# A change to a kernel

A Trainium2 kernel in raw Bass. Each change is traced through the code before it is run; then its result is given, and at the end why.

## The inputs

From the reference program:

~~~python
kernel_name = 'mk_gnn_resnorm_d1_gnn_r32_0fb87e'
~~~

The reference program's inputs, by name, type and shape:

~~~text
x: float32 [3125, 64]
src: int32 [103125]
dst: int32 [103125]
L0_gnn_l0_Wl: float32 [64, 256]
L0_gnn_l0_bl: float32 [256]
L0_gnn_l0_Wr: float32 [64, 256]
L0_gnn_l0_br: float32 [256]
L0_gnn_l0_att: float32 [4, 64]
L0_gnn_l0_bias: float32 [256]
L0_gnn_l1_Wl: float32 [256, 256]
L0_gnn_l1_bl: float32 [256]
L0_gnn_l1_Wr: float32 [256, 256]
L0_gnn_l1_br: float32 [256]
L0_gnn_l1_att: float32 [4, 64]
L0_gnn_l1_bias: float32 [256]
L0_gnn_l2_Wl: float32 [256, 256]
L0_gnn_l2_bl: float32 [256]
L0_gnn_l2_Wr: float32 [256, 256]
L0_gnn_l2_br: float32 [256]
L0_gnn_l2_att: float32 [4, 64]
L0_gnn_l2_bias: float32 [256]
L0_gnn_l3_Wl: float32 [256, 64]
L0_gnn_l3_bl: float32 [64]
L0_gnn_l3_Wr: float32 [256, 64]
L0_gnn_l3_br: float32 [64]
L0_gnn_l3_att: float32 [1, 64]
L0_gnn_l3_bias: float32 [64]
L0_gnn_ln_w: float32 [64]
L0_gnn_ln_b: float32 [64]
~~~

## The kernel

This version passes the check below. Parts that the changes do not touch are left out, as marked.

~~~python
from contextlib import ExitStack
import concourse.bass as bass
from concourse import mybir
F32 = mybir.dt.float32
BF16 = mybir.dt.bfloat16
I32 = mybir.dt.int32
ALU = mybir.AluOpType
ACT = mybir.ActivationFunctionType
AX = mybir.AxisListType
P = 128
CT = 32
GT = 4
NG = CT // GT
HMAX = 4
# ... lines 15 to 19 left out
PARTS = 3
MG = 7
# ... lines 22 to 31 left out
def program(nc, x, src, dst, layers, ln_w, ln_b, out):
    N, F = x.shape
    E = src.shape[0]
    NB = ceil_div(N, P)
    OT = ceil_div(E, P)
    NC = ceil_div(OT + NB - 1, CT)
    NC += NC % 2
    NT = NC * CT
    TG = ceil_div(NT, P)
    NL = len(layers)
    HS = [lay["att"].shape[0] for lay in layers]
    FS = [h * F for h in HS]
    FP = [max(f, P) for f in FS]
    WR = [FP[l] + HMAX for l in range(NL)]
    WS = [FS[l] + 2 * HS[l] for l in range(NL)]
    KI = [F] + FS[:-1]
# ... lines 48 to 53 stand in the diff
    LASTN = N - (NB - 1) * P
    NPAD = (OT + 1) * P - E
    W_DMAS = [0]
    for l in range(NL):
        W_DMAS.append(W_DMAS[-1] + 16 * (2 * KC[l] + HS[l]))
    W_DMAS = W_DMAS[1:]
    V_DMAS = 16 * 3
    STARTS = [NB * q // MG for q in range(MG + 1)]
    group_of = [q for q in range(MG) for _ in range(STARTS[q], STARTS[q + 1])]
    with ExitStack() as ctx:
        def sb(name, shape, dt=F32):
            return ctx.enter_context(nc.sbuf_tensor(name, shape, dt))
        def sem(name):
            return ctx.enter_context(nc.semaphore(name))
# ... lines 68 to 74 left out
        table = [dram(f"table{l}", (NB * P, WR[l])) for l in range(NL)]
        ring = sb("ring", [P, 2 * CT * WROW])
        acc = sb("acc", [P, NB, WSUM])
        xr_parts = sb("xr_parts", [P, PARTS, NB, FMAX], BF16)
        s_self = sb("s_self", [P, NB, HMAX])
# ... lines 80 to 84 left out
        ones = sb("ones", [P, P])
# ... lines 86 to 90 left out
        pen_f = sb("pen_f", [P, NC, P], BF16)
        pen_b = sb("pen_b", [P, NC, P], BF16)
        chunk_cont = sb("chunk_cont", [1, NC])
        row_pen_f = sb("row_pen_f", [1, NC, CT], BF16)
        row_pen_b = sb("row_pen_b", [1, NC, CT], BF16)
        heads_pen_f = sb("heads_pen_f", [1, HMAX, CT + 1])
        heads_pen_b = sb("heads_pen_b", [1, HMAX, CT])
        carry_pen_f = sb("carry_pen_f", [1, NC, CT], BF16)
        carry_pen_b = sb("carry_pen_b", [1, NC, CT], BF16)
# ... lines 100 to 103 left out
        weighted = sb("weighted", [P, 2, GT, WSUM])
# ... lines 105 to 111 left out
        prob_e = sb("prob_e", [P, 2, CT, HMAX])
        max_e = sb("max_e", [P, 2, CT, HMAX])
        run_in = sb("run_in", [1, HMAX, CT + 1])
        run_row = sb("run_row", [1, HMAX, CT + 1])
        back_row = sb("back_row", [1, HMAX, CT])
        linear = sb("linear", [P, P])
        carry_b = sb("carry_b", [1, HMAX, CT])
        boundary = sb("boundary", [1, 2, HMAX])
        first_hot = sb("first_hot", [1, P])
        carry_col = sb("carry_col", [P, 2 + HMAX])
        rescale = sb("rescale", [P, HMAX])
        bias_out = sb("bias_out", [P, FMAX])
        att_hi = sb("att_hi", [P, FMAX])
        att_lo = sb("att_lo", [P, FMAX])
        att_cols = sb("att_cols", [P, 2, 2 * CT - HMAX])
        node_mask = sb("node_mask", [P, NB])
# ... lines 128 to 133 stand in the diff
        ps_s = ctx.enter_context(nc.psum_tensor("ps_s", [P, 512], F32))
        ps_m = ctx.enter_context(nc.psum_tensor("ps_m", [P, 512], F32))
        ps_o = ctx.enter_context(nc.psum_tensor("ps_o", [P, 2, 512], F32))
        assert 2 * AREA + 4 * FMAX + 8 * NB * HMAX <= 2 * CT * WROW
        spare = ring[:, 2 * AREA:]
        weights = spare[:, 0:4 * FMAX].rearrange("p (k f) -> p k f", k=2)
        small = spare[:, 4 * FMAX:4 * FMAX + 8 * NB * HMAX].rearrange("p (k n) -> p k n", k=8)
        tmp = relu_z[:, :, :, :, :].rearrange("p a t k e -> p (a t k e)").rearrange("p (k f) -> p k f", f=FMAX)
        assert AREA + 4 * FMAX <= CT * WR[0] and max(WR) == WR[0] and (NC - 1) % 2 == 1
        bias_in, bias_rest = (ring[0:PARTS, AREA + k * 2 * FMAX:AREA + (k + 1) * 2 * FMAX] for k in range(2))
        PM_L, PM_F, PM_C, PM_B = P, 2 * P, 3 * P, 3 * P + 2
        PM_PROB, PM_MAX = PM_L, PM_F
# ... lines 146 to 163 left out
        x_in = sem("x_in")
        att_room = sem("att_room")
        vectors_in = sem("vectors_in")
        weights_in = sem("weights_in")
        att_ready = sem("att_ready")
        bias_ready = sem("bias_ready")
        h_ready = sem("h_ready")
        turned = sem("turned")
        turned_out = sem("turned_out")
# ... lines 173 to 186 stand in the diff
        merge_exp = sem("merge_exp")
        merge_weights = sem("merge_weights")
        self_ready = sem("self_ready")
        stat_ready = sem("stat_ready")
        stat_sum = sem("stat_sum")
        x_again_room = sem("x_again_room")
        root_go = sem("root_go")
        root_done = sem("root_done")
        result_ready = sem("result_ready")
# ... lines 196 to 213 left out
        block = ctx.enter_context(nc.Block())
        tile_of, copies = score[0:CT, :], run_bwd[0:CT, 0:P // 2].bitcast(BF16)
        back_in = shifted[0:1, :].rearrange("o (h t) -> o h t", h=HMAX)
        att_new = att_cols[:, :, CT - HMAX:CT]
        def area(which, width):
            o = which * AREA
            return ring[:, o:o + NB * width].rearrange("p (b f) -> p b f", b=NB)
        def turned_in(l):
            return ring[:, AREA:AREA + KC[l] * NB * P].rearrange("p (k n) -> p k n", k=KC[l])
# ... lines 223 to 228 stand in the diff
            v = ring[:, o:o + n]
            return v if dt == F32 else v.bitcast(dt)
        TP = TG * P
        dst_l, dst_f, junk = prep(0, EROW, I32), prep(EROW, EROW), prep(2 * EROW, EROW)
        PR = 3 * EROW
        dst_r, src_r = prep(PR, TP, I32), prep(PR + TP, TP, I32)
        loc_w, valid, key_w, src_w = (prep(PR + k * TP, TP) for k in (2, 3, 4, 5))
        loc_bf = ring[:, PR + 6 * TP:PR + 6 * TP + TP // 2].bitcast(BF16)
# ... lines 237 to 246 left out
        key_t = [ring[:, k * NC * P:(k + 1) * NC * P].rearrange("p (c e) -> p c e", c=NC) for k in range(3)]
        o = 3 * NC * P
# ... lines 249 to 251 left out
        pen_parts = [(pen, c0, min(4, NC - c0)) for pen in (pen_f, pen_b) for c0 in range(0, NC, 4)]
        def rows(l, x2, t, n):
            s = (x2 * CT + t) * WR[l]
            return ring[:, s:s + n * WR[l]].rearrange("p (t w) -> p t w", t=n)
# ... lines 256 to 261 left out
        def edge_phase(eng, l, run):
            b = l * NC
            for c, scores, softmax, old, new in ((b, True, False, False, False), (b + 1, True, True, False, True)):
                run((None, c), scores, softmax, slots((None, c), old, new))
            for k in range(2, NC):
                run((None, b + k), True, True, slots((None, b + k), True, True))
            for c, scores, softmax, old, new in ((b + NC, False, True, True, True), (b + NC + 1, False, False, True, False)):
# ... lines 269 to 278 left out
        def local(l, c, a, b):
            return lin(shift(c, -l * NC), a, b)
        def at_least(eng, s, value):
            if not isinstance(value, int) or value > 0:
                eng.wait_ge(s, value)
# ... lines 284 to 286 left out
        def _(sp):
# ... lines 288 to 321 left out
            def load_vectors(l):
                lay = layers[l]
                for q, name in enumerate(("bl", "br")):
                    sp.dma_start(bias_in[:, q * FS[l]:(q + 1) * FS[l]], broadcast(lay[name], PARTS)).then_inc(vectors_in, 16)
                sp.dma_start(att_hi[:, 0:FS[l]], broadcast(lay["att"].rearrange("h f -> (h f)"))).then_inc(vectors_in, 16)
            def load_weights(l):
                lay = layers[l]
                if l > 0:
                    sp.wait_ge(prepared, l * NC * NG)
                for q, name in enumerate(("Wl", "Wr")):
                    for k in range(KC[l]):
                        sp.dma_start(weights[0:KP[l], k, q * FS[l]:(q + 1) * FS[l]],
                                     lay[name][k * P:k * P + KP[l], :]).then_inc(weights_in, 16)
                with nc.allow_non_contiguous_dma(reason="a column of attention weights"):
                    for h in range(HS[l]):
                        a = h * F % P
                        sp.dma_start(att_new[a:a + F, h * F // P, h:h + 1],
                                     lay["att"][h, :].rearrange("(f o) -> f o", o=1)).then_inc(weights_in, 16)
            def local_destinations(l, c, j):
                at_least(sp, oht_ready, lin(c, NG // 2, j - 1))
                sp.dma_start(locbc[:, j % 2, :],
                             loc_d[bass.ds(local(l, c, CT, j * 2 * GT), 2 * GT), :]
                             .rearrange("t e -> (t e)").rearrange("(o f) -> o f", o=1).partition_broadcast(P)[:, 0, :]
                             ).then_inc(loc_in[j % 2], 16)
            sp.wait_ge(att_room, 1)
            load_vectors(0)
            for l in range(NL):
# ... lines 349 to 355 stand in the diff
                if l == 0:
                    local_destinations(0, (None, 0), 0)
                for c in range(2):
                    for j in range(1, NG // 2 + 1):
                        local_destinations(l, (None, l * NC + c), j)
                for k in range(2, NC):
                    for j in range(1, NG // 2 + 1):
                        local_destinations(l, (None, l * NC + k), j)
                sp.wait_ge(prepared, (l + 1) * NC * NG - NG)
                if l < NL - 1:
                    load_vectors(l + 1)
                sp.dma_start(area(0, WR[l]), table[l].rearrange("(b p) f -> p b f", p=P)).then_inc(table_again, 16)
# ... lines 368 to 373 left out
            sp.dma_start(out[0:(NB - 1) * P, :].rearrange("(b p) f -> p b f", p=P),
                         area(1, F)[:, 0:NB - 1, :]).then_inc(result_out, 16)
            sp.dma_start(out[(NB - 1) * P:N, :], area(1, F)[0:LASTN, NB - 1, :]).then_inc(result_out, 16)
            sp.wait_ge(result_out, 32)
        @block.gpsimd
        def _(pool):
            n = [0]
            def link(ins):
                n[0] += 1
                ins.then_inc(pool_own, 1)
                pool.wait_ge(pool_own, n[0])
# ... lines 385 to 391 left out
            pool.iota(tile_of.rearrange("t (k g h) -> t k g h", k=GT, g=NG), pattern=[[1, GT], [GT, NG], [0, HMAX]],
                      base=0, channel_multiplier=0, allow_small_or_imprecise_dtypes=True)
            pool.memset(ones[:, :], 1.0)
            pool.memset(ones_rows[:, :], 1.0)
# ... lines 396 to 408 left out
            def gather(l, c, first):
# ... lines 410 to 412 left out
                for g in range(NG):
                    at_least(pool, prepared, lin(c, NG, g + 1 - 2 * NG))
# ... lines 415 to 420 left out
            def node_phase(l):
                fs = FS[l]
                pool.wait_ge(vectors_in, V_DMAS * (l + 1))
                pool.tensor_scalar(att_lo[:, 0:fs], att_hi[:, 0:fs], SLOPE_ATT, None, ALU.mult)
                link(pool.tensor_copy(bias_part[:, 0, 0:2 * fs], bias_in[:, 0:2 * fs]))
                pool.tensor_scalar(att_hi[:, 0:fs], att_hi[:, 0:fs], 1.0 - SLOPE_ATT, None, ALU.mult)
                link(pool.tensor_tensor(bias_rest[:, 0:2 * fs], bias_in[:, 0:2 * fs], bias_part[:, 0, 0:2 * fs], ALU.subtract))
                link(pool.tensor_copy(bias_part[:, 1, 0:2 * fs], bias_rest[:, 0:2 * fs]))
                link(pool.tensor_tensor(bias_rest[:, 0:2 * fs], bias_rest[:, 0:2 * fs], bias_part[:, 1, 0:2 * fs], ALU.subtract))
                pool.tensor_scalar(bias_rest[:, 0:2 * fs], bias_rest[:, 0:2 * fs], ident[0:PARTS, 2:3], None, ALU.mult)
                link(pool.tensor_scalar(bias_part[:, 0, 0:2 * fs], bias_part[:, 0, 0:2 * fs], ident[0:PARTS, 0:1], None, ALU.mult))
                link(pool.tensor_scalar(bias_part[:, 1, 0:2 * fs], bias_part[:, 1, 0:2 * fs], ident[0:PARTS, 1:2], None, ALU.mult))
                link(pool.tensor_tensor(bias_part[:, 0, 0:2 * fs], bias_part[:, 0, 0:2 * fs], bias_part[:, 1, 0:2 * fs], ALU.add))
                link(pool.tensor_tensor(bias_rows[:, 0:2 * fs], bias_part[:, 0, 0:2 * fs], bias_rest[:, 0:2 * fs], ALU.add))
                pool.wait_ge(weights_in, W_DMAS[l])
                hh = HS[l]
                if hh < HMAX:
# ... lines 438 to 473 stand in the diff
                    gather(l, (None, l * NC + k), False)
            for q in range(MG):
                merge(NL - 1, q)
        @block.scalar
        def _(act):
            def relu(l, c, g):
                v = lin(c, NG, g)
                act.wait_ge(z_ready, lin(c, NG, g + 1))
                at_least(act, scored, lin(c, NG, g - 1))
                nk = FP[l] // P
                act.activation(relu_z[:, g % 2, :, 0:nk, :],
                               ps_z[:, g % 2, :, :].rearrange("p a b -> p (a b)")[:, 0:GT * nk * P]
                               .rearrange("p (t k e) -> p t k e", t=GT, k=nk), ACT.Relu).then_inc(relu_ready, 1)
            def linear_part(l, c):
                act.activation(linear[:, :].rearrange("p (k g h) -> p k g h", k=GT, g=NG),
                               rows(l, par(c), 0, CT)[:, :, FP[l]:FP[l] + HMAX].rearrange("p (g k) h -> p k g h", k=GT),
                               ACT.Copy).then_inc(linear_ready, 1)
# ... lines 491 to 494 left out
            def per_edge(l, c):
                act.wait_ge(sm_p, lin(c, SP_, 3))
                for d, o in ((prob_e, PM_PROB), (max_e, PM_MAX)):
                    act.activation(d[:, par(c), :, :].rearrange("p (g k) h -> p k g h", k=GT),
                                   ps_m[:, o:o + P].rearrange("p (k g h) -> p k g h", k=GT, g=NG),
                                   ACT.Copy).then_inc(sm_a, 1)
            def row_penalties(l, c):
                at_least(act, sm_v, lin(c, SV, 8 - SV))
                for d, v in ((heads_pen_f[:, :, 1:CT + 1], row_pen_f), (heads_pen_b[:, :, :], row_pen_b)):
                    ins = act.activation(d, v[:, bass.ds(local(l, c, 1, 0), 1), :].broadcast_to([1, HMAX, CT]), ACT.Copy)
                ins.then_inc(row_pen, 1)
            def weight_columns(l, c, g):
                h = HS[l]
                w = weighted[:, g % 2, :, :]
                act.wait_ge(sm_a, lin(c, SA, 4))
                at_least(act, summed, lin(c, CT, GT * (g - 1)))
                t = slice(g * GT, (g + 1) * GT)
                act.activation(w[:, :, 0:h * (F + 1)].rearrange("p t (h f) -> p t h f", h=h)[:, :, :, F],
                               prob_e[:, par(c), t, 0:h], ACT.Copy)
                act.activation(w[:, :, h * (F + 1):h * (F + 2)], max_e[:, par(c), t, 0:h],
                               ACT.Copy).then_inc(columns, 1)
# ... lines 516 to 531 left out
            def pen_copies():
                for j, (pen, c0, n) in enumerate(pen_parts):
                    act.wait_ge(pens_copied, j + 1)
                    act.activation(pen[:, c0:c0 + n, :], ps_z[:, j // 2 % 2, j % 2, 0:n * P].rearrange("p (c e) -> p c e", c=n),
                                   ACT.Copy).then_inc(pens_ready, 1)
            act.wait_ge(lists_ready, 1)
            for l in range(NL):
                for b in range(NB + 2):
                    if b < NB:
                        act.wait_ge(turned, l * NB + b + 1)
                        act.activation(turned_in(l)[0:KP[l], :, b * P:(b + 1) * P],
                                       ps_z[0:KP[l], b % 4 // 2, b % 2, 0:KC[l] * P].rearrange("p (k n) -> p k n", k=KC[l]),
                                       ACT.Copy).then_inc(turned_out, 1)
# ... lines 545 to 554 stand in the diff
                act.wait_ge(merge_ready, l + 1)
                for k in (2, 3):
                    ins = act.activation(small[:, k, :], small[:, k, :], ACT.Exp)
                ins.then_inc(merge_exp, 1)
            for q, v in enumerate((tiny[:, 3:4], small[:, 2, 0:NB])):
                act.wait_ge(root_go, q + 1)
                act.activation(y_root(q), v, ACT.Sqrt).then_inc(root_done, 1)
        @block.tensor
        def _(pe):
            pe.wait_ge(const_ready, 2)
            pe.wait_ge(counts_ready, 1)
            pe.matmul(ps_m[:, 0:NB - 1], ones[0:EDIV, :], cnt[0:EDIV, :], start=True, stop=True).then_inc(counts_sum, 1)
            pe.wait_ge(keys_ready, 1)
            for g in range(TG):
                if g >= 2:
                    pe.wait_ge(taken, g - 1)
                for k, w in enumerate((loc_w, src_w)):
                    ins = pe.transpose(ps_o[:, g % 2, k * P:(k + 1) * P], w[:, g * P:(g + 1) * P], ident[:, :])
                ins.then_inc(prep_turned, 1)
            def z_tile(l, c, g, k, blk):
                x2, nk = par(c), FP[l] // P
                z = ps_z[:, g % 2, :, :].rearrange("p a b -> p (a b)")
# ... lines 577 to 585 left out
                for q in range(nk):
                    for r in range(PARTS):
                        ins = pe.matmul(zk[q], xr_parts[:, r, bass.ds(blk, 1), q * P:(q + 1) * P].rearrange("p b f -> p (b f)"),
                                        oht[:, g // 2 % 2, (g % 2 * GT + k) * P:(g % 2 * GT + k + 1) * P],
                                        start=False, stop=(r == PARTS - 1 and q == nk - 1))
                if k == GT - 1:
                    ins.then_inc(z_ready, 1)
            def scores_of_group(l, c, g):
                hh, nk = HS[l], FP[l] // P
                if g == 0 and not (c[0] is None and c[1] == l * NC):
                    pe.wait_ge(sm_v, lin(shift(c, -1), SV, 1))
                pe.wait_ge(relu_ready, lin(c, NG, g + 1))
                for q in range(nk):
                    for k in range(GT):
                        ins = pe.matmul(ps_s[k * CT:(k + 1) * CT, 0:P], att_cols[:, q, CT - HMAX * (g + 1):2 * CT - HMAX * (g + 1)],
                                        relu_z[:, g % 2, k, q, :], start=(g == 0 and q == 0), stop=False)
                if g == NG - 1:
                    pe.wait_ge(linear_ready, lin(c, 1, 1))
                    ins = pe.matmul(ps_s[:, 0:P], linear[:, :], ident[:, :], start=False, stop=True)
                ins.then_inc(scored, 1)
            def softmax(l, c, step):
                pe.wait_ge(sm_v, lin(c, SV, (3, 14, 20)[step]))
                if step == 0:
                    at_least(pe, sm_a, lin(c, SA, 0))
                    pe.transpose(ps_m[0:1, PM_L:PM_L + P], run_fwd[:, P - 1:P], ident[:, :])
                    ins = pe.transpose(ps_m[0:1, PM_F:PM_F + P], run_bwd[:, 0:1], ident[:, :])
                elif step == 1:
                    for q, v in enumerate((run_fwd[0:1, :], run_bwd[0:1, :])):
                        pe.matmul(ps_m[:, PM_C + q:PM_C + q + 1], v,
                                  ones[0:1, 0:1], start=True, stop=True)
                    ins = pe.matmul(ps_m[:, PM_B:PM_B + HMAX], first_hot[:, :], boundary[:, 1, :], start=True, stop=True)
                else:
                    pe.wait_ge(sm_a, lin(c, SA, 1))
                    pe.transpose(ps_m[:, PM_PROB:PM_PROB + P], prob_t[:, :], ident[:, :])
                    ins = pe.transpose(ps_m[:, PM_MAX:PM_MAX + P], max_last[:, :], ident[:, :])
                ins.then_inc(sm_p, 1)
            def sum_tile(l, c, g, k):
# ... lines 623 to 625 left out
                at_least(pe, flushed, lin(c, CT, g * GT + k - 1))
                pe.matmul(ps_o[:, k % 2, 0:WS[l]], oh[:, g % 2, k, :], weighted[:, g % 2, k, 0:WS[l]],
                          start=True, stop=True).then_inc(summed, 1)
            def run_chunk(l):
                def run(c, scores, soft, plan):
                    for g, _, sums, _ in plan:
# ... lines 632 to 634 left out
                        for k in range(GT):
                            if scores:
                                z_tile(l, c, g, k, blks[k])
                            if sums:
                                sum_tile(l, *sums, k)
# ... lines 640 to 643 left out
                return run
            def total(q):
                pe.wait_ge(stat_ready, q + 1)
                pe.matmul(ps_m[:, q:q + 1], ones[:, :], tiny[:, q:q + 1], start=True, stop=True).then_inc(stat_sum, 1)
            for l in range(NL):
                if l == 0:
                    pe.wait_ge(x_in, 32)
                pe.wait_ge(att_ready, l + 1)
                for b in range(NB + 1):
# ... lines 653 to 659 stand in the diff
                        ins.then_inc(turned, 1)
                    if b == 0:
                        pe.wait_ge(taken, TG)
                        continue
# ... lines 664 to 675 stand in the diff
                        if j < 4:
                            pe.wait_ge(turned_out, NB)
                        else:
                            pe.wait_ge(pens_ready, j - 3)
                        pe.matmul(ps_z[:, j // 2 % 2, j % 2, 0:n * P], copies,
                                  pen[0:CT, c0:c0 + n, :].rearrange("t c e -> t (c e)"), start=True, stop=True
                                  ).then_inc(pens_copied, 1)
                    pe.wait_ge(pens_ready, len(pen_parts))
                edge_phase(pe, l, run_chunk(l))
            total(0)
            total(1)
        @block.vector
        def _(dve):
            n = [0]
            def link(ins):
                n[0] += 1
                ins.then_inc(dve_own, 1)
                dve.wait_ge(dve_own, n[0])
            dve.memset(acc[:, :, :], 0.0)
# ... lines 695 to 702 left out
            dve.sem_inc(h_ready, MG)
            dve.wait_ge(dst_in, 16)
            link(dve.tensor_copy(dst_f[0:EDIV, :], dst_l[0:EDIV, :]))
            for b in range(1, NB):
                link(dve.tensor_scalar(junk[0:EDIV, :], dst_f[0:EDIV, :], float(b * P), None, ALU.is_lt))
                link(dve.tensor_reduce(cnt[0:EDIV, b - 1:b], junk[0:EDIV, :], AX.X, ALU.add))
# ... lines 709 to 716 left out
            link(dve.tensor_tensor_scan(cmod, cdelta, czero, 0.0, ALU.add, ALU.add))
            link(dve.tensor_tensor(cfloor, cfloor, cmod, ALU.add))
# ... lines 719 to 722 left out
            def wide(v):
                return v.unsqueeze(1).broadcast_to([P, TG, NB - 1])
            link(dve.tensor_tensor(ge3, tile_no[:, :].unsqueeze(2).broadcast_to([P, TG, NB - 1]), wide(cfloor), ALU.is_ge))
            link(dve.tensor_tensor(ged3, ge3, wide(cdelta), ALU.mult))
            link(dve.tensor_reduce(blk_f, ge3, AX.X, ALU.add))
            link(dve.tensor_reduce(run_f, ged3, AX.X, ALU.add))
            link(dve.tensor_tensor(run_f, tile_no[:, :], run_f, ALU.subtract))
# ... lines 730 to 735 left out
            link(dve.tensor_tensor(loc3, dst3, blk128.unsqueeze(2).broadcast_to([P, TG, P]), ALU.subtract))
# ... lines 737 to 739 left out
            link(dve.tensor_scalar(key_w, dst_r, 1.0, None, ALU.add))
            link(dve.tensor_tensor(key_w, key_w, valid, ALU.mult))
            link(dve.tensor_scalar(loc_w, loc_w, 1.0, None, ALU.add))
            link(dve.tensor_tensor(loc_w, loc_w, valid, ALU.mult))
            link(dve.tensor_scalar(loc_w, loc_w, -1.0, None, ALU.add))
# ... lines 745 to 759 left out
            def penalty(o, v):
                link(dve.tensor_scalar(o, v, -1.0, BIG, ALU.add, ALU.mult))
# ... lines 762 to 773 left out
            def node_phase(l):
                hh, fs = HS[l], FS[l]
                if l > 0:
                    merge_weights_of(l - 1)
                    merge(l - 1, 0)
                tab = area(0, WR[l])
                if FP[l] > fs:
                    dve.memset(xr_parts[:, :, :, fs:FP[l]], 0.0)
# ... lines 782 to 818 stand in the diff
                dve.tensor_scalar(oht[:, j % 2, :], locbc[:, j % 2, :], iota_col[:, 0:1], None,
                                  ALU.is_equal).then_inc(oht_ready, 1)
            def softmax(l, c, step):
                def done(k):
                    dve.wait_ge(sm_v, lin(c, SV, k))
                hh = HS[l]
                cl = local(l, c, 1, 0)
                def of_chunk(v):
# ... lines 827 to 835 left out
                if step == 0:
# ... lines 837 to 839 left out
                    dve.tensor_tensor_scan(run_fwd[:, :], flat(of_chunk(pen_f)), score[:, :], -BIG,
                                           ALU.add, ALU.max).then_inc(sm_v, 1)
                    dve.tensor_tensor_scan(run_bwd[:, ::-1], flat(of_chunk(pen_b)), score[:, ::-1],
                                           -BIG, ALU.add, ALU.max).then_inc(sm_v, 1)
                elif step == 1:
# ... lines 845 to 850 left out
                    dve.tensor_tensor_scan(run_row[:, :, :].rearrange("o h t -> o (h t)"),
                                           heads_pen_f[:, :, :].rearrange("o h t -> o (h t)"),
                                           run_in[:, :, :].rearrange("o h t -> o (h t)"), -BIG,
                                           ALU.add, ALU.max).then_inc(sm_v, 1)
                    done(6)
                    dve.tensor_tensor_scan(back_row[:, :, :].rearrange("o h t -> o (h t)")[:, ::-1],
                                           heads_pen_b[:, :, :].rearrange("o h t -> o (h t)")[:, ::-1],
                                           back_in[:, :, :].rearrange("o h t -> o (h t)")[:, ::-1], -BIG,
                                           ALU.add, ALU.max).then_inc(sm_v, 1)
                    done(7)
                    dve.tensor_tensor(placed(run_fwd), tiles(run_row, 0, CT),
                                      of_chunk(carry_pen_f).broadcast_to([1, HMAX, CT]).rearrange("o h (g k) -> o h g k", k=GT),
                                      ALU.add).then_inc(sm_v, 1)
                    done(8)
                    dve.tensor_tensor(carry_b[:, :, 0:CT - 1], back_row[:, :, 1:CT],
                                      of_chunk(carry_pen_b)[:, :, 0:CT - 1].broadcast_to([1, HMAX, CT - 1]),
                                      ALU.add).then_inc(sm_v, 1)
                    dve.tensor_tensor(boundary[:, 0, :], run_in[:, :, 0], back_row[:, :, 0],
                                      ALU.subtract).then_inc(sm_v, 1)
# ... lines 870 to 876 left out
                else:
                    dve.wait_ge(sm_p, lin(c, SP_, 2))
                    dve.tensor_copy(carry_col[:, :], ps_m[:, PM_C:PM_B + HMAX]).then_inc(sm_v, 1)
                    done(15)
                    dve.tensor_tensor_scan(run_fwd[:, :], flat(of_chunk(pen_f)), score[:, :], carry_col[:, 0:1],
                                           ALU.add, ALU.max).then_inc(sm_v, 1)
                    dve.tensor_tensor_scan(run_bwd[:, ::-1], flat(of_chunk(pen_b)), score[:, ::-1],
                                           carry_col[:, 1:2], ALU.add, ALU.max).then_inc(sm_v, 1)
# ... lines 885 to 887 left out
                    dve.tensor_tensor(shifted[:, :], score[:, :], edge_max[:, :], ALU.subtract).then_inc(sm_v, 1)
                    dve.scalar_tensor_tensor(out=max_last[:, ::-1], in0=flat(of_chunk(pen_b)), scalar=-1.0 / BIG,
                                             in1=edge_max[:, ::-1], op0=ALU.mult, op1=ALU.mult).then_inc(sm_v, 1)
            def one_hot(l, c, g):
                dve.tensor_tensor(oh[:, g % 2, :, :], iota_row[:, :].unsqueeze(1).broadcast_to([P, GT, P]),
                                  loc_e[:, bass.ds(local(l, c, CT, g * GT), GT)].unsqueeze(2).broadcast_to([P, GT, P]),
                                  ALU.is_equal)
            def weigh(l, c, g):
                hh = HS[l]
                dve.wait_ge(sm_a, lin(c, SA, 3))
                dve.tensor_tensor(weighted[:, g % 2, :, 0:hh * (F + 1)].rearrange("p t (h f) -> p t h f", h=hh)[:, :, :, 0:F],
                                  rows(l, par(c), g * GT, GT)[:, :, 0:FS[l]].rearrange("p t (h f) -> p t h f", h=hh),
                                  prob_e[:, par(c), g * GT:(g + 1) * GT, 0:hh].unsqueeze(3).broadcast_to([P, GT, hh, F]),
                                  ALU.mult).then_inc(prepared, 1)
            def flush(l, c, t, blk):
                hh = HS[l]
                if t == 0:
                    a = acc[:, bass.ds(blk, 1), 0:hh * (F + 1)].rearrange("p b (h f) -> p (b h) f", h=hh)
                    at_least(dve, flushed, lin(c, CT, 0))
                    dve.tensor_tensor(a, a, rescale[:, 0:hh].unsqueeze(2).broadcast_to([P, hh, F + 1]),
                                      ALU.mult).then_inc(rescaled, 1)
                    dve.wait_ge(rescaled, lin(c, 1, 1))
                a = acc[:, bass.ds(blk, 1), 0:WS[l]].rearrange("p b f -> p (b f)")
                at_least(dve, flushed, lin(c, CT, t))
                dve.wait_ge(summed, lin(c, CT, t + 1))
                dve.tensor_tensor(a, a, ps_o[:, t % 2, 0:WS[l]], ALU.add).then_inc(flushed, 1)
            def run_chunk(l):
                def run(c, scores, soft, plan):
                    for g, before, sums, ahead in plan:
                        if before and sums:
                            blks = blocks_of(dve, l, sums[0], sums[1] * GT - 1, GT)
                        elif sums:
                            blks = (None,) + blocks_of(dve, l, sums[0], sums[1] * GT, GT - 1)
                        elif before:
                            blks = blocks_of(dve, l, before[0], before[1] * GT + GT - 1, 1)
                        if scores and g == 0 and c[0] is None and c[1] == 0:
                            one_hot_t(l, c, 0)
                        if before:
# ... lines 926 to 932 stand in the diff
                        if ahead:
                            one_hot(l, *ahead)
                        if sums:
                            flush(l, sums[0], sums[1] * GT + 1, blks[2])
                        if ahead:
                            weigh(l, *ahead)
                        if sums:
                            flush(l, sums[0], sums[1] * GT + 2, blks[3])
                return run
            def merge_views(l):
                hh = HS[l]
                def v(k):
                    return small[:, k, :].rearrange("p (b h) -> p b h", b=NB)[:, :, 0:hh]
                return hh, FS[l], v, acc[:, :, 0:hh * (F + 1)].rearrange("p b (h f) -> p b h f", h=hh)
            def merge_weights_of(l):
                hh, fs, v, sums = merge_views(l)
                dve.wait_ge(flushed, (l + 1) * NT)
                l_acc, m_acc, self_ = sums[:, :, :, F], acc[:, :, hh * (F + 1):hh * (F + 2)], s_self[:, :, 0:hh]
                if l == 0 or hh < HMAX:
# ... lines 952 to 954 left out
                link(dve.tensor_tensor(v(0), v(0), m_acc, ALU.add))
                link(dve.tensor_tensor(v(1), v(0), self_, ALU.max))
                dve.tensor_tensor(v(2), v(0), v(1), ALU.subtract)
                link(dve.tensor_tensor(v(3), self_, v(1), ALU.subtract))
# ... lines 959 to 961 left out
                link(dve.tensor_tensor(v(4), v(4), v(3), ALU.add))
                link(dve.reciprocal(v(5), v(4)))
                dve.tensor_tensor(v(6), v(2), v(5), ALU.mult)
                link(dve.tensor_tensor(v(7), v(3), v(5), ALU.mult))
                dve.sem_inc(merge_weights, 1)
            def merge(l, q):
                hh, fs, v, sums = merge_views(l)
                b0, b1 = STARTS[q], STARTS[q + 1]
                x_sums = sums[:, b0:b1, :, 0:F]
# ... lines 971 to 982 stand in the diff
            link(dve.memset(att_cols[:, :, :], 0.0))
            dve.sem_inc(att_room, 1)
            for l in range(NL):
                node_phase(l)
                if l == 0:
                    dve.wait_ge(pens_ready, len(pen_parts))
                edge_phase(dve, l, run_chunk(l))
            merge_weights_of(NL - 1)
            for q in range(MG):
# ... lines 992 to 995 left out
            h, sq = area(1, F), area(0, F)
            def over_nodes(v):
                return v.unsqueeze(1).broadcast_to([P, NB, F])
            def over_features(v):
                return v.unsqueeze(2).broadcast_to([P, NB, F])
            def total(q, v):
                link(dve.tensor_reduce(small[:, 0, 0:NB], v, AX.X, ALU.add))
                link(dve.tensor_tensor(small[:, 0, 0:NB], small[:, 0, 0:NB], node_mask[:, :], ALU.mult))
                link(dve.tensor_reduce(tiny[:, q:q + 1], small[:, 0, 0:NB], AX.X, ALU.add))
                dve.sem_inc(stat_ready, 1)
                dve.wait_ge(stat_sum, q + 1)
                link(dve.tensor_scalar(tiny[:, 2 + q:3 + q], ps_m[:, q:q + 1], 1.0 / (N * F), None, ALU.mult))
            def inverse_root(y, v, t, q):
# ... lines 1009 to 1013 left out
                link(dve.tensor_scalar(t, t, -0.5, 1.5, ALU.mult, ALU.add))
                link(dve.tensor_tensor(y, y, t, ALU.mult))
            link(dve.tensor_tensor(h, h, x_place, ALU.add))
            total(0, h)
            link(dve.tensor_scalar(h, h, tiny[:, 2:3], None, ALU.subtract))
            link(dve.tensor_tensor(sq, h, h, ALU.mult))
            total(1, sq)
            link(dve.tensor_scalar(tiny[:, 3:4], tiny[:, 3:4], EPS, None, ALU.add))
# ... lines 1022 to 1024 left out
            link(dve.tensor_tensor(h, h, over_nodes(lnw[:, 1, :]), ALU.add))
            link(dve.tensor_tensor(h, h, x_place, ALU.add))
            mean, rstd, var = (small[:, k, 0:NB] for k in range(3))
            link(dve.tensor_reduce(mean, h, AX.X, ALU.add))
            link(dve.tensor_scalar(mean, mean, 1.0 / F, None, ALU.mult))
            link(dve.tensor_tensor(h, h, over_features(mean), ALU.subtract))
            link(dve.tensor_tensor(sq, h, h, ALU.mult))
            link(dve.tensor_reduce(rstd, sq, AX.X, ALU.add))
            link(dve.tensor_scalar(var, rstd, 1.0 / F, EPS, ALU.mult, ALU.add))
# ... lines 1034 to 1056 left out
~~~

## The check

Each version is built for the chip and then run in the instruction-level simulator with its race detector on. The run must end, and the outputs must be finite and agree with the reference within bounds. A version can fail by a data race, a semaphore race, a deadlock, NaN or inf, wrong values, a read of memory that it has not written, or a refusal by the build. The simulator fills memory that was never written with NaN and refuses most reads of bytes that still belong to an earlier tile.

## Change 1, to the kernel above

~~~diff
--- before.py
+++ after.py
@@ -48,6 +48,7 @@
     KC = [ceil_div(k, P) for k in KI]
     KP = [min(k, P) for k in KI]
     WROW, WSUM, FMAX = max(WR), max(WS), max(FS)
+    KC_MAX = max(KC)
     AREA = NB * WROW
     EDIV = max(d for d in range(1, P + 1) if E % d == 0)
     EROW = E // EDIV
@@ -128,6 +129,7 @@
         bias_part = sb("bias_part", [PARTS, 2, 2 * FMAX], BF16)
         bias_rows = sb("bias_rows", [PARTS, 2 * FMAX], BF16)
         ones_rows = sb("ones_rows", [PARTS, P], BF16)
+        q_cols = sb("q_cols", [P, 3, HMAX])
         lnw = sb("lnw", [P, 2, F])
         tiny = sb("tiny", [P, 8])
         ps_z = ctx.enter_context(nc.psum_tensor("ps_z", [P, 2, 2, 512], F32))
@@ -173,14 +175,16 @@
         projected = sem("projected")
         parted = sem("parted")
         second = sem("second")
-        q_ready = sem("q_ready")
+        q_product = sem("q_product")
+        q_weights = sem("q_weights")
         rest_ready = sem("rest_ready")
-        q_used = sem("q_used")
+        third = sem("third")
+        z_kept = sem("z_kept")
         taken = sem("taken")
         self_scored = sem("self_scored")
         self_summed = sem("self_summed")
         acc_clear = sem("acc_clear")
-        table_ready = sem("table_ready")
+        q_kept = sem("q_kept")
         table_out = sem("table_out")
         table_again = sem("table_again")
         merge_ready = sem("merge_ready")
@@ -223,6 +227,10 @@
         x_place = acc[:, :, 0:F]
         def layer_in(l, b, k):
             return x_place[:, b, :] if l == 0 else area(0, WR[l - 1])[:, b, k * P:k * P + KP[l]]
+        def rest_of(b, n):
+            return tmp[:, 3 + b % 5, 0:n]
+        def q_place(b):
+            return ps_z[:, b % 4 // 2, b % 2, KC_MAX * P:KC_MAX * P + HMAX]
         def bank(b):
             return (ps_o[:, 0, :], ps_o[:, 1, :], ps_s[:, :], ps_m[:, :])[b % 4]
         def prep(o, n, dt=F32):
@@ -349,7 +357,7 @@
                 load_weights(l)
                 for q in range(MG):
                     b0, b1 = STARTS[q], STARTS[q + 1]
-                    sp.wait_ge(table_ready, l * MG + q + 1)
+                    sp.wait_ge(z_kept, l * NB + b1)
                     sp.dma_start(table[l][b0 * P:b1 * P, :].rearrange("(b p) f -> p b f", p=P),
                                  area(0, WR[l])[:, b0:b1, :]).then_inc(table_out, 16)
                 sp.dma_start(bias_out[:, 0:FS[l]], broadcast(layers[l]["bias"])).then_inc(bias_ready, 16)
@@ -438,36 +446,36 @@
                     pool.memset(att_new[:, :, hh:HMAX], 0.0)
                 link(pool.tensor_scalar(att_new[:, :, 0:hh], att_new[:, :, 0:hh], 1.0 - SLOPE_ATT, None, ALU.mult))
                 pool.sem_inc(att_ready, 1)
+                for k in range(KC[l]):
+                    pool.tensor_tensor(tmp[0:KP[l], k, 0:fs], weights[0:KP[l], k, 0:fs], att_lo[0:KP[l], 0:fs], ALU.mult)
+                pool.tensor_tensor(tmp[0:1, 2, 0:fs], bias_in[0:1, 0:fs], att_lo[0:1, 0:fs], ALU.mult).then_inc(q_product, 1)
                 if l > 0:
                     merge(l - 1, 0)
                 for b in range(NB):
                     if l > 0 and b == STARTS[group_of[b]] and group_of[b] + 1 < MG:
                         merge(l - 1, group_of[b] + 1)
-                    if b > 0 and b == STARTS[group_of[b]]:
-                        clear(l, group_of[b] - 1)
-                    pool.wait_ge(parted, l * NB + b + 1)
-                    if l * NB + b >= 2:
-                        pool.wait_ge(q_used, l * NB + b - 1)
-                    pool.tensor_tensor(tmp[:, 3 + b % 2, 0:fs], area(0, WR[l])[:, b, 0:fs], att_lo[:, 0:fs],
-                                       ALU.mult).then_inc(q_ready, 1)
-                clear(l, MG - 1)
-            def clear(l, q):
-                pool.wait_ge(turned, l * NB + STARTS[q + 1])
-                pool.memset(acc[:, STARTS[q]:STARTS[q + 1], :], 0.0).then_inc(acc_clear, 1)
+                    pool.wait_ge(second, l * NB + b + 1)
+                    pool.tensor_tensor(xr_parts[:, 2, b, 0:fs], rest_of(b, fs), xr_parts[:, 1, b, 0:fs],
+                                       ALU.subtract).then_inc(third, 1)
             def merge(l, q):
                 hh = HS[l]
                 if q == 0:
                     pool.wait_ge(table_again, 16 * (l + 1))
                     pool.wait_ge(merge_weights, l + 1)
+                    pool.wait_ge(bias_ready, 16 * (l + 1))
                 b0, b1 = STARTS[q], STARTS[q + 1]
-                xs = area(0, WR[l])[:, b0:b1, 0:FS[l]].rearrange("p b (h f) -> p b h f", h=hh)
+                y = area(0, WR[l])[:, b0:b1, 0:FS[l]]
+                xs = y.rearrange("p b (h f) -> p b h f", h=hh)
                 w = small[:, 7, :].rearrange("p (b h) -> p b h", b=NB)[:, b0:b1, 0:hh]
-                pool.tensor_tensor(xs, xs, w.unsqueeze(3).broadcast_to([P, b1 - b0, hh, F]), ALU.mult).then_inc(self_ready, 1)
+                link(pool.tensor_tensor(xs, xs, w.unsqueeze(3).broadcast_to([P, b1 - b0, hh, F]), ALU.mult))
+                pool.tensor_tensor(y, y, bias_out[:, 0:FS[l]].unsqueeze(1).broadcast_to([P, b1 - b0, FS[l]]),
+                                   ALU.add).then_inc(self_ready, 1)
             for l in range(NL):
                 if l == 0:
                     pool.wait_ge(lists_ready, 1)
                 node_phase(l)
                 pool.wait_ge(table_out, 16 * MG * (l + 1))
+                pool.wait_ge(q_kept, l + 1)
                 for c in range(2):
                     gather(l, (None, l * NC + c), l == 0)
                 for k in range(2, NC):
@@ -545,10 +553,11 @@
                     if b >= 1 and b <= NB:
                         act.wait_ge(projected, l * NB + b)
                         act.activation(area(0, WR[l])[:, b - 1, 0:FS[l]], bank(b - 1)[:, 0:FS[l]], ACT.Copy)
+                        act.activation(area(0, WR[l])[:, b - 1, FP[l]:FP[l] + HS[l]], q_place(b - 1)[:, 0:HS[l]], ACT.Copy)
                         act.activation(xr_parts[:, 0, b - 1, 0:FS[l]], bank(b - 1)[:, FS[l]:2 * FS[l]], ACT.Copy).then_inc(parted, 1)
                     if b >= 2:
                         act.wait_ge(rest_ready, l * NB + b - 1)
-                        act.activation(xr_parts[:, 1, b - 2, 0:FS[l]], tmp[:, 5 + (b - 2) % 3, 0:FS[l]], ACT.Copy).then_inc(second, 1)
+                        act.activation(xr_parts[:, 1, b - 2, 0:FS[l]], rest_of(b - 2, FS[l]), ACT.Copy).then_inc(second, 1)
                 if l == 0:
                     pen_copies()
                 edge_phase(act, l, run_chunk(l))
@@ -653,7 +662,8 @@
                     if b < NB:
                         if b == STARTS[group_of[b]]:
                             pe.wait_ge(h_ready, l * MG + group_of[b] + 1)
-                        at_least(pe, turned_out, l * NB + b - 3 if b >= 4 else 0)
+                        if b >= 4:
+                            pe.wait_ge(parted, l * NB + b - 3)
                         for k in range(KC[l]):
                             ins = pe.transpose(ps_z[0:KP[l], b % 4 // 2, b % 2, k * P:(k + 1) * P],
                                                layer_in(l, b, k), ident[:, :])
@@ -664,12 +674,19 @@
                     a = b - 1
                     pe.wait_ge(turned_out, l * NB + a + 1)
                     if a >= 4:
-                        pe.wait_ge(rest_ready, l * NB + a - 3)
+                        pe.wait_ge(z_kept, l * NB + a - 3)
                     z = bank(a)[:, 0:2 * FS[l]]
                     for k in range(KC[l]):
                         pe.matmul(z, turned_in(l)[0:KP[l], k, a * P:(a + 1) * P],
                                   weights[0:KP[l], k, 0:2 * FS[l]], start=(k == 0), stop=False)
-                    pe.matmul(z, ones_rows[:, :], bias_rows[:, 0:2 * FS[l]], start=False, stop=True).then_inc(projected, 1)
+                    pe.matmul(z, ones_rows[:, :], bias_rows[:, 0:2 * FS[l]], start=False, stop=True)
+                    if a == 0:
+                        pe.wait_ge(q_weights, l + 1)
+                    for k in range(KC[l]):
+                        pe.matmul(q_place(a)[:, 0:HS[l]], turned_in(l)[0:KP[l], k, a * P:(a + 1) * P],
+                                  q_cols[0:KP[l], k, 0:HS[l]], start=(k == 0), stop=False)
+                    pe.matmul(q_place(a)[:, 0:HS[l]], ones[0:1, :], q_cols[0:1, 2, 0:HS[l]], start=False, stop=True
+                              ).then_inc(projected, 1)
                 if l == 0:
                     pe.wait_ge(lists_ready, 1)
                     for j, (pen, c0, n) in enumerate(pen_parts):
@@ -782,37 +799,38 @@
                 dve.wait_ge(att_ready, l + 1)
                 def heads(v):
                     return v.rearrange("p (h f) -> p h f", h=hh)
-                for b in range(NB + 1):
-                    z, rest = tmp[:, b % 3, 0:fs], tmp[:, 5 + b % 3, 0:fs]
-                    if l > 0 and b < NB and b == STARTS[group_of[b]] and group_of[b] + 1 < MG:
+                dve.wait_ge(q_product, l + 1)
+                for k in range(KC[l]):
+                    dve.tensor_reduce(q_cols[0:KP[l], k, 0:hh], heads(tmp[0:KP[l], k, 0:fs]), AX.X, ALU.add)
+                dve.tensor_reduce(q_cols[0:1, 2, 0:hh], heads(tmp[0:1, 2, 0:fs]), AX.X, ALU.add).then_inc(q_weights, 1)
+                for b in range(NB):
+                    if l > 0 and b == STARTS[group_of[b]] and group_of[b] + 1 < MG:
                         merge(l - 1, group_of[b] + 1)
-                    if b < NB:
-                        xr = bank(b)[:, fs:2 * fs]
-                        dve.wait_ge(parted, l * NB + b + 1)
-                        if FP[l] > fs:
-                            dve.memset(tab[:, b, fs:WR[l]], 0.0)
-                        dve.tensor_tensor(z, tab[:, b, 0:fs], xr, ALU.add)
-                        dve.tensor_tensor(rest, xr, xr_parts[:, 0, b, 0:fs], ALU.subtract).then_inc(rest_ready, 1)
-                    if b > 0:
-                        a = b - 1
-                        dve.wait_ge(q_ready, l * NB + a + 1)
-                        dve.tensor_reduce(tab[:, a, FP[l]:FP[l] + hh], heads(tmp[:, 3 + a % 2, 0:fs]), AX.X, ALU.add)
-                        dve.wait_ge(second, l * NB + a + 1)
-                        dve.tensor_tensor(xr_parts[:, 2, a, 0:fs], tmp[:, 5 + a % 3, 0:fs], xr_parts[:, 1, a, 0:fs],
-                                          ALU.subtract).then_inc(q_used, 1)
-                        dve.wait_ge(self_scored, l * NB + a + 1)
-                        dve.tensor_reduce(s_self[:, a, 0:hh], heads(tmp[:, a % 3, 0:fs]), AX.X, ALU.add).then_inc(self_summed, 1)
-                    if b < NB:
-                        dve.wait_ge(rest_ready, l * NB + b + 1)
-                        dve.scalar_tensor_tensor(out=z, in0=z, scalar=0.0, in1=att_hi[:, 0:fs], op0=ALU.max,
-                                                 op1=ALU.mult).then_inc(self_scored, 1)
-                    if b > 0:
-                        if a == STARTS[group_of[a] + 1] - 1:
-                            dve.wait_ge(self_summed, l * NB + a + 1)
-                            g = slice(STARTS[group_of[a]], a + 1)
-                            dve.tensor_tensor(s_self[:, g, 0:hh], s_self[:, g, 0:hh], tab[:, g, FP[l]:FP[l] + hh],
-                                              ALU.add).then_inc(table_ready, 1)
-                dve.wait_ge(acc_clear, (l + 1) * MG)
+                    xr = bank(b)[:, fs:2 * fs]
+                    dve.wait_ge(parted, l * NB + b + 1)
+                    if b >= 5:
+                        dve.wait_ge(third, l * NB + b - 4)
+                    dve.tensor_tensor(rest_of(b, fs), xr, xr_parts[:, 0, b, 0:fs], ALU.subtract).then_inc(rest_ready, 1)
+                    if FP[l] > fs:
+                        dve.memset(tab[:, b, fs:FP[l]], 0.0)
+                    dve.tensor_tensor(acc[:, b, 0:fs], tab[:, b, 0:fs], xr, ALU.add).then_inc(z_kept, 1)
+                dve.tensor_copy(s_self[:, :, 0:hh], tab[:, :, FP[l]:FP[l] + hh]).then_inc(q_kept, 1)
+            def self_scores(l, q):
+                hh, fs = HS[l], FS[l]
+                b0, b1 = STARTS[q], STARTS[q + 1]
+                z = acc[:, b0:b1, 0:fs]
+                part = weighted[:, 0, 0, 0:(b1 - b0) * hh].rearrange("p (b h) -> p b h", h=hh)
+                if q == 0:
+                    dve.wait_ge(z_kept, (l + 1) * NB)
+                    dve.wait_ge(q_kept, l + 1)
+                dve.scalar_tensor_tensor(out=z, in0=z, scalar=0.0,
+                                         in1=att_hi[:, 0:fs].unsqueeze(1).broadcast_to([P, b1 - b0, fs]),
+                                         op0=ALU.max, op1=ALU.mult).then_inc(self_scored, 1)
+                dve.wait_ge(self_scored, l * MG + q + 1)
+                dve.tensor_reduce(part, z.rearrange("p b (h f) -> p b h f", h=hh), AX.X, ALU.add).then_inc(self_summed, 1)
+                dve.wait_ge(self_summed, l * MG + q + 1)
+                dve.tensor_tensor(s_self[:, b0:b1, 0:hh], s_self[:, b0:b1, 0:hh], part, ALU.add)
+                dve.memset(acc[:, b0:b1, :], 0.0).then_inc(acc_clear, 1)
             def one_hot_t(l, c, j):
                 dve.wait_ge(loc_in[j % 2], lin(c, 32, 16 * (j // 2 + 1)))
                 at_least(dve, z_ready, lin(c, NG, 2 * j - 2))
@@ -926,7 +944,11 @@
                             flush(l, before[0], before[1] * GT + GT - 1, blks[0])
                         if soft and 0 < g <= SP_:
                             softmax(l, shift(c, -1), g - 1)
+                        if c == (None, l * NC) and g < MG:
+                            self_scores(l, g)
                         if sums:
+                            if c == (None, l * NC + 1) and sums[1] == 0:
+                                dve.wait_ge(acc_clear, (l + 1) * MG)
                             flush(l, sums[0], sums[1] * GT, blks[1])
                         if scores and g % 2 == 1:
                             one_hot_t(l, c, g // 2 + 1)
@@ -971,12 +993,9 @@
                 y = area(0, WR[l])[:, b0:b1, 0:fs]
                 xs = y.rearrange("p b (h f) -> p b h f", h=hh)
                 h = y if l < NL - 1 else area(1, F)[:, b0:b1, :]
-                if q == 0:
-                    dve.wait_ge(bias_ready, 16 * (l + 1))
                 link(dve.tensor_tensor(x_sums, x_sums, v(6)[:, b0:b1, :].unsqueeze(3).broadcast_to([P, b1 - b0, hh, F]), ALU.mult))
                 dve.wait_ge(self_ready, l * MG + q + 1)
                 link(dve.tensor_tensor(xs, x_sums, xs, ALU.add))
-                link(dve.tensor_tensor(y, y, bias_out[:, 0:fs].unsqueeze(1).broadcast_to([P, b1 - b0, fs]), ALU.add))
                 link(dve.scalar_tensor_tensor(out=h, in0=y, scalar=SLOPE_OUT, in1=y, op0=ALU.mult, op1=ALU.max))
                 if l < NL - 1:
                     dve.sem_inc(h_ready, 1)
~~~

### Trace

1. The diff, hunk by hunk.
- Setup: `KC_MAX`; new SBUF `q_cols [P, 3, HMAX]`.
- Semaphores: `q_ready`, `q_used` and `table_ready` go; `q_product`, `q_weights`, `third`, `z_kept` and `q_kept` come.
- `rest_of(b)` is `tmp` slices 3 to 7; `q_place(b)` is `HMAX` columns of a `ps_z` bank, from `KC_MAX * P`.
- SP: the table store waits `z_kept` per group.
- Pool: products into `tmp` 0, 1 and 2 after `att_ready`; `third` writes `xr_parts` part 2; `clear` goes; `merge` adds the bias; a `q_kept` wait precedes the gathers.
- ACT: copies `q_place` to the table column; the second part reads `rest_of`.
- PE: the transposes wait `parted`; the projection waits `z_kept`; q matmuls go into `q_place`.
- DVE: the reductions fill `q_cols`; the block loop keeps z in `acc`; `self_scores` runs in the edge phase; a wait on `acc_clear` precedes the first flush; the bias add goes.

2. PSUM use of `q_place`. For b = 0, 1, 2, 3 the banks of `ps_z` are (0,0), (0,1), (1,0), (1,1), and b = 4 returns to (0,0). With at most two K tiles the columns are 256 to 259, inside 512. Question: does the `start=True` of the q matmul damage transposes not yet copied out? PE has `pe.wait_ge(turned_out, l * NB + a + 1)` before it, so the bank has been read. Does the transpose of b = 4 overwrite q of block 0 too early? It waits `parted >= l*NB + 1`. ACT increments `parted` on the copy of `xr_parts` part 0, after its q copy in a strict FIFO. On PE the K=1 bias matmul has partition 0 on both sides, and all operands are F32. That part closes.

3. Projection banks `bank(a)`. ACT reads the left and right halves before `parted`. DVE reads `xr` in the subtract and the z add, and `z_kept` comes last. The matmul for a = 4 waits `z_kept >= l*NB + 1`, after both reads of block 0. Closed.

4. `tmp` slices. `rest_of(5)` returns to slice 3; DVE waits `third >= l*NB + 1` at b = 5, so Pool has finished with block 0. ACT's read of that slice precedes it through `second`. Slices 0 to 2 belong only to the products, read by DVE after `q_product`. For l = 1 the products could meet PE reads of `relu_z`, of which `tmp` is a view. `weights_in` for l > 0 follows `sp.wait_ge(prepared, l * NC * NG)`, and the last `weigh` comes after all scores. Closed.

5. Inputs of the products. Pool reads `weights`, `att_lo` and `bias_in[0:1, 0:fs]`. `weights` lies in `spare = ring[:, 2 * AREA:]`, and nothing in the node phase writes there before PE has used it. `bias_in` is different:
`ring[0:PARTS, AREA + k * 2 * FMAX:...]` with k = 0, so it starts at column AREA. The turned input is
`ring[:, AREA:AREA + KC[l] * NB * P]`, also from column AREA. The two share partitions 0 to 2.
In the version before, every printed read of `bias_in` is a linked Pool instruction ahead of `pool.sem_inc(att_ready, 1)`. The new read,
`pool.tensor_tensor(tmp[0:1, 2, 0:fs], bias_in[0:1, 0:fs], att_lo[0:1, 0:fs], ALU.mult).then_inc(q_product, 1)`, stands after that increment.

6. Can ACT write these columns before the read ends? Take l = 0, b = 0.
- Pool does `sem_inc(att_ready, 1)`, then the first weight product, then the bias product.
- PE waits `x_in >= 32`, `att_ready >= 1`, `h_ready >= 1`. `h_ready` was raised by `dve.sem_inc(h_ready, MG)` at the start. It then transposes block 0 and raises `turned` to 1.
- ACT has passed `lists_ready`, which Pool also passed before its node phase. It waits `turned >= 1` and writes `turned_in(0)[0:KP[0], :, 0:P]`: ring columns AREA to AREA+127, partition 0 included.
Pool's read covers columns AREA to AREA+fs-1 of partition 0, so the bytes overlap.

7. Does another wait order them? `q_product` is awaited only by DVE, which raises `q_weights`. PE waits for `q_weights` only at `if a == 0:`, on the pass b = 1, after the projection of block 0, which itself waits `turned_out`. So the transpose of block 0 and ACT's copy stand ahead of that wait. `pe.wait_ge(taken, TG)` comes after the transposes and concerns prep. ACT's loop body for b = 0 has only the `turned` wait. Nothing orders Pool's read with ACT's write. The Trainium skill's big-picture page calls unsynchronised concurrent access by independent engines a real hazard. Were ACT first, the q bias would hold turned x values.

8. Layer 1. Here `h_ready` comes from DVE's `merge(l - 1, 0)`, which waits `self_ready`, raised by Pool's merge later in its program. The products precede that merge, so this layer is better ordered; layer 0 has no such merge.

9. `xr_parts` part 2. Pool now writes it with `third`. The only printed waits on `third` are DVE's, `third >= l*NB + b - 4`, so the last five blocks are not covered there. PE's `z_tile` reads all three parts. Its lines 577 to 585 are left out, but unchanged lines cannot wait on the new name. The gathers follow on Pool in program order, while the GPSIMD page says consecutive Pool instructions are no barrier between its cores. This is a second suspicion, dependent on unseen gather waits, and later in time.

10. `acc` and `self_scores`. z of block b overwrites `x_place` after its transpose, ordered through `parted`. `self_scores` runs for g = 0 to 6 in the first chunk, MG = 7 against NG = 8 groups. `acc_clear` reaches MG*(l+1) before the first flush. `part` in `weighted` slot 0 is written and read by DVE at these points; ordering against `weigh` and ACT's columns depends partly on left-out plan lines, with no verdict drawn.

11. Padding columns `FP+hh` to `FP+HMAX` are no longer zeroed where `FP > fs`. With `hh < HMAX` stale ring values would enter the table. This comes later.

12. Weighing: the unsynchronised pair on `ring` column AREA, Pool's `bias_in` read against ACT's first `turned_in` write, exists at the first block of layer 0 on every schedule and no printed wait covers it. The missing `third` order comes second. The forecast is a data race.

Verdict before the run: it fails with a data race (chance of passing: 7 in 100).

### Result

The version failed with a data race.

~~~text
RaceCondition: Single-core race (core 0)
WRITE(ring) without proper synchronization with prior op READ(ring) which is Pool instruction #46, but this WRITE is only synchronized with Pool instructions through #44.
Prior Instruction I-1128 :  PL TensorTensor out=[dt.float32@relu_z_set+512:[[2048, 1], [1, 256]]] in=[dt.float32@ring_set+6500:[[16640, 1], [1, 256]], dt.float32@att_lo_set:[[256, 1], [1, 256]]] op=AluOpType.mult  update:S[q_product]++1
Current Instruction I-13253 : ACT Activation wait:S[turned]>=1 out=[dt.float32@ring_set+6500:[[16640, 64], [1, 128]]] in=[dt.float32@ps_z_set:[[2048, 64], [1, 128]], 0, 1, 0] func=ActivationFunctionType.Copy  update:S[turned_out]++1
~~~

## Trying a fix

Steps 5 to 7 found it: Pool #46, I-1128, reads ring+6500; ACT I-13253 is ordered only through #44. `att_ready` must follow the read. Step 9's `third` needs a PE wait. `wait_ge(turned_out, NB)` likewise precedes pen matmuls covering unread `q_place` columns; `parted` orders them.

~~~diff
--- before.py
+++ after.py
@@ -446,8 +446,9 @@
                     pool.memset(att_new[:, :, hh:HMAX], 0.0)
                 link(pool.tensor_scalar(att_new[:, :, 0:hh], att_new[:, :, 0:hh], 1.0 - SLOPE_ATT, None, ALU.mult))
-                pool.sem_inc(att_ready, 1)
                 for k in range(KC[l]):
                     pool.tensor_tensor(tmp[0:KP[l], k, 0:fs], weights[0:KP[l], k, 0:fs], att_lo[0:KP[l], 0:fs], ALU.mult)
-                pool.tensor_tensor(tmp[0:1, 2, 0:fs], bias_in[0:1, 0:fs], att_lo[0:1, 0:fs], ALU.mult).then_inc(q_product, 1)
+                link(pool.tensor_tensor(tmp[0:1, 2, 0:fs], bias_in[0:1, 0:fs], att_lo[0:1, 0:fs], ALU.mult))
+                pool.sem_inc(att_ready, 1)
+                pool.sem_inc(q_product, 1)
                 if l > 0:
                     merge(l - 1, 0)
@@ -692,5 +693,5 @@
                     for j, (pen, c0, n) in enumerate(pen_parts):
                         if j < 4:
-                            pe.wait_ge(turned_out, NB)
+                            pe.wait_ge(parted, NB)
                         else:
                             pe.wait_ge(pens_ready, j - 3)
@@ -699,4 +700,5 @@
                                   ).then_inc(pens_copied, 1)
                     pe.wait_ge(pens_ready, len(pen_parts))
+                pe.wait_ge(third, (l + 1) * NB)
                 edge_phase(pe, l, run_chunk(l))
             total(0)
~~~

The linked bias product completes before `att_ready`, hence before any transpose and ACT's ring write. `parted` at `NB` puts the last `q_place` read ahead of the pen matmuls, and `third` at `(l + 1) * NB` puts the last part and `tmp` reads ahead of the edge phase. Every awaited increment comes from node-phase work that needs no later PE instruction, so no deadlock is expected. Orders resting on left-out gather and plan lines, and the unzeroed pad columns, remain the risk. Chance of passing: 72 in 100.

The patched version passed the check.

The pass confirms that the reported race is gone. The patch cures it: the bias read completes before `att_ready`. It gives up the overlap of the weight products with the first transposes, more order than that read needs. The `parted` and `third` waits were not tested alone, and the need for `third` rests partly on left-out lines. Step 11's unzeroed pad columns stay open. The patched version was not run on a chip.

## Why change 1 failed

The rule comes from the Trainium skill's big-picture page: engines run independently, and unsynchronised access to the same memory is a real hazard. Some wait on the next writer's path must therefore depend on the completion of every other engine's read of the bytes it overwrites. Here the only such path starts at `att_ready`. In the version before, the printed `bias_in` reads were linked ahead of `att_ready`, which protected them. A chip could read turned x as bias.

The same rule governs `q_place`: a matmul into a bank needs waits that cover every read of that bank so far in the quadrants it writes, and `turned_out` counts an earlier read.

The trace in hindsight. Steps 5 to 7 decided it.

Step 2's "That part closes" is false. It checked only the next transposes. In layer 0 the `pen_parts` matmuls write the same `ps_z` banks after `pe.wait_ge(turned_out, NB)`, while ACT reads `q_place` of the last two blocks after its final `turned_out`. The patched version waits `parted` there; that hunk was not run alone.

Step 9's missing `third` order rested on left-out lines, and the message names `ring`, not `xr_parts`, so it is not the fault reported. Step 4's "Closed" went too far: it left out the end of the node phase, where ACT's `relu` writes `relu_z` over the `rest_of` slices and no printed wait puts Pool's last reads of them first. The patched version's PE wait on `third` before the edge phase covers both.

Step 10 stayed open on lines not printed and step 11 stayed open too, and that code is unchanged in the patched version.

To carry over. When a change adds a read of a buffer that shares bytes with a later one, check that some wait on the next writer's path depends on that read's completion, whether through the existing semaphore or another. When a bank gains a new reader, recheck every later writer's wait on it.
